# A change to a kernel

A Trainium2 kernel in raw Bass. Each change is traced through the code before it is run; then its result is given, and at the end why.

## The inputs

From the reference program:

~~~python
kernel_name = 'mk_flamingo_gated_d1_seqx_r4_2958f5'
~~~

The reference program's inputs, by name, type and shape:

~~~text
x: float32 [16, 256, 256]
ctx_1024: float32 [16, 256, 256]
g_xattn: float32 [1]
g_ffn: float32 [1]
L0_xattn_igate_w: float32 [8, 768]
L0_xattn_igate_b: float32 [8]
L0_xattn_fgate_w: float32 [8, 768]
L0_xattn_fgate_b: float32 [8]
L0_xattn_ln_scale: float32 [256]
L0_ffn_gate_w: float32 [256, 8]
L0_ffn_ew1: float32 [8, 256, 512]
L0_ffn_ew2: float32 [8, 256, 512]
L0_ffn_ew3: float32 [8, 512, 256]
L0_ffn_sw1: float32 [256, 512]
L0_ffn_sw2: float32 [256, 512]
L0_ffn_sw3: float32 [512, 256]
~~~

## The kernel

This version passes the check below. Parts that the changes do not touch are left out, as marked.

~~~python
import math
from contextlib import ExitStack
import concourse.bass as bass
from concourse import mybir
F32 = mybir.dt.float32
F16 = mybir.dt.float16
BF16 = mybir.dt.bfloat16
I32 = mybir.dt.int32
U32 = mybir.dt.uint32
ALU = mybir.AluOpType
ACT = mybir.ActivationFunctionType
AX = mybir.AxisListType
P = 128
# ... lines 14 to 20 left out
def wait_from(eng, sem, value):
    if isinstance(value, int) and value <= 0:
        return
    eng.wait_ge(sem, value)
class Steps:
    def __init__(self, eng, sem, base=0):
        self.eng, self.sem, self.base, self.n = eng, sem, base, 0
# ... lines 28 to 37 left out
def looped(eng, unroll, first, end, step):
    with eng.Fori(0, (end - first) // unroll) as i:
        for u in range(unroll):
            step(unroll * i + (first + u), (first + u) % unroll, i + (first + u) // unroll)
def within(b, lag, batches):
    return not isinstance(b, int) or 0 <= b - lag < batches
def flamingo_block(nc, x, ctx_in, g_xattn, g_ffn, igate_w, igate_b, fgate_w, fgate_b, ln_scale,
                   gate_w, ew1, ew2, ew3, sw1, sw2, sw3, out):
    B, S, D = x.shape
    NH = igate_w.shape[0]
    DH = D // NH
    VW = DH + 1
    E = gate_w.shape[1]
    HID = ew1.shape[2]
    TPB = S // P
    TT = B * TPB
# ... lines 54 to 57 left out
    assert BH == P and DH == 32 and HID == 4 * P and TPB == 2
    QK_SCALE = DH ** -0.5
    HSIDE = TPB * (NH // 2) * (DH + 1)
    KH = HID // P
    PIECE = C * HID
    PIECES = 3 * (E + 1)
    TOP = 2
    NT = (TOP * TT * P + E * (P - 1)) // P
# ... lines 66 to 71 stand in the diff
            return stack.enter_context(nc.sbuf_tensor(name, shape, dt))
        def sem(name):
            return es.enter_context(nc.semaphore(name))
# ... lines 75 to 77 left out
        qk = nc.dram_tensor("qk_split", [B, 2, 2, NH, DH, S], F16, kind="Internal").ap()
        slots = nc.dram_tensor("slots", [FILL * (B - 2) * P, ROW // 2], U32, kind="Internal").ap()
        slots_h = slots.bitcast(F16)
        slots_k = slots.rearrange("(k p) w -> p k w", p=P)
        am = nc.dram_tensor("gate_parts", [3, 2, BH, S], BF16, kind="Internal").ap()
        ident = sb("ident", [P, P], F32)
        ident_h = sb("ident_h", [P, P], F16)
# ... lines 85 to 90 left out
        xr = xr_w[:].bitcast(F16)
        rg = sb("rg", [P, C, E], F32)
        rg16 = sb("rg16", [P, 2, C, E], F16)
        half = sb("half", [P, TT], F32)
# ... lines 95 to 103 left out
        early = ExitStack()
        with early:
            shared_pieces = sb("shared_pieces", [P, 3, 2, PIECE], F16, early)
# ... lines 107 to 112 left out
            ks = sb("ks", [P, 2, NH, S], F16, early)
            qs = sb("qs", [P, 2, NH, S], F16, early)
            a_rows = sb("a_rows", [P, 2, NH, S], BF16, early)
            m_rows = sb("m_rows", [P, 2, NH, S], BF16, early)
            loading = ExitStack()
            with loading:
# ... lines 119 to 122 left out
                gw = sb("gw", [P, 2, 2, C, 2 * NH], F16, loading)
                gw_tmp = sb("gw_tmp", [P, C, 2 * NH], F32, loading)
                split = sb("split", [P, 4, 2, 2, C, S], F16, loading)
                g_tok = sb("g_tok", [P, TPB, 2, BH], F32, loading)
                am32 = sb("am32", [P, 2, S], F32, loading)
                am_r = sb("am_r", [P, 2, S], F32, loading)
                am_p = sb("am_p", [P, 3, 2, S], BF16, loading)
            ones, zf, zt, lf, cs, nd, en_h = (xr_w[:, k, 0:S].bitcast(F32) for k in range(7))
# ... lines 131 to 142 left out
            xn = sb("xn", [P, 2, TPB, D], F32, early)
        w16 = sb("w16", [P, PIECES, 2, PIECE], F16)
        xt = sb("xt", [P, 4, 2 * C, P], F16)
        slot_xt = sb("slot_xt", [P, 4, 2 * C, P], F16)
        slot_i = sb("slot_i", [P, TOP, TT], U32)
        tile_e = sb("tile_e", [P, NT], I32)
# ... lines 149 to 186 stand in the diff
        hid_x = [turning[:, 2 + k].rearrange("p (c s) -> p c s", s=P) for k in range(2)]
        meta = xr_w[:, :, D:ROW // 2].bitcast(F32)
        gates_ps = ps[:, 4, :].rearrange("p (t g n) -> p t g n", t=TPB, g=2)
# ... lines 190 to 192 left out
        consts, pool_step, half_set = sem("consts"), sem("pool_step"), sem("half_set")
# ... lines 194 to 202 left out
        dve_step, x_stats_done, division, residual_added = (
            sem(n) for n in ("dve_step", "x_stats_done", "division", "residual_added"))
        heads_in = [sem(f"heads_in{u}") for u in range(2)]
        arg_ready, s_ready, decay_ready, c_ready, h_ready, h_read = (
            sem(n) for n in ("arg_ready", "s_ready", "decay_ready", "c_ready", "h_ready", "h_read"))
# ... lines 208 to 214 left out
        row_normal, row_hi, row_lo = sem("row_normal"), sem("row_hi"), sem("row_lo")
# ... lines 216 to 226 left out
        piece_hi, piece_lo = sem("piece_hi"), sem("piece_lo")
        up1, up2, silu, hid_ready, hid_hi, hid_lo, down_done = (
            sem(n) for n in ("up1", "up2", "silu", "hid_ready", "hid_hi", "hid_lo", "down_done"))
        y_ready, y_out = sem("y_ready"), sem("y_out")
# ... lines 231 to 233 left out
        def _(sp):
# ... lines 235 to 264 left out
            def load_piece(src, slot):
                sp.dma_start(stage[:, slot], src).then_inc(stage_in[slot], 16)
            def expert_piece(e, m):
                w, chunks = ((ew1, C), (ew2, C), (ew3, KH))[m]
                return w[at(e)].rearrange("e (c p) n -> p (e c) n", c=chunks)
            sw_pieces = [w.rearrange("(c p) n -> p c n", p=P) for w in (sw1, sw2, sw3)]
            for k in range(2):
                load_piece(sw_pieces[k], k)
# ... lines 273 to 277 left out
            def turn_rows(b, u):
                sp.wait_ge(row_lo, b + 1)
                if not isinstance(b, int) or b > 1:
                    sp.wait_ge(logits_done, TPB * (b - 1))
                sp.sem_inc(turn_order, 1)
                for t in range(TPB):
                    sp.dma_start_transpose(slot_xt[:, 2 * u + t],
                                           xr[:, at(TPB * b + t), 0:2 * D].rearrange("p o d -> p (o d)")
                                           ).then_inc(row_turned[2 * u + t], 16)
            def turn_pair(m, q, last_use=None):
                if not isinstance(m, int) or m > 1:
                    sp.wait_ge(up2, 2 * m - 2)
                    sp.sem_inc(turn_order, 1)
                for t in range(TPB):
                    sp.dma_start_transpose(xt[:, 2 * q + t],
                                           xr[:, at(TPB * m + t), 0:2 * D].rearrange("p o d -> p (o d)")
                                           ).then_inc(xt_in[2 * q + t], 16)
# ... lines 295 to 300 stand in the diff
                    load_piece(sw_pieces[2], 0)
                if 2 < b < 5:
                    sp.wait_ge(piece_lo, b - 1)
                    load_piece(expert_piece(0, b - 3), b % 2)
# ... lines 305 to 311 stand in the diff
            for b in range(B - 2, B):
# ... lines 313 to 332 stand in the diff
                wait_from(sp, up2, TT + k - 3)
                sp.sem_inc(turn_order, 1)
                sp.dma_start_transpose(slot_xt[:, u], slots_h[at(P * k, P), 0:2 * D]).then_inc(slot_xt_in[u], 16)
            def turn_hid(k, u):
                sp.wait_ge(hid_lo, TT + k + 1)
                sp.sem_inc(turn_order, 1)
                if not isinstance(k, int) or k > 1:
                    sp.wait_ge(down_done, TT + k - 1)
                sp.sem_inc(turn_order, 1)
# ... lines 342 to 348 stand in the diff
            for k in range(4):
                turn_and_load(k, k, 0)
            looped(sp, 4, 4, NT - 7, turn_and_load)
            for k in range(NT - 7, NT - 4):
                turn_and_load(k, k % 4, k // 4)
            for k in range(NT - 4, NT):
                turn_hid(k, k)
            for p in range(2):
                sp.wait_ge(added[p], 16 * ((NT + 1 - p) // 2))
        @block.gpsimd
        def _(pool):
            order = Steps(pool, pool_step)
            order.then(nc.gpsimd.memset(ident[:], 0.0))
            order.then(nc.gpsimd.affine_select(out=ident[:], in_=ident[:], compare_op=ALU.not_equal, fill=1.0,
# ... lines 363 to 365 left out
            order.then(nc.gpsimd.affine_select(out=causal[:], in_=causal[:], compare_op=ALU.is_ge, fill=MASKED,
# ... lines 367 to 370 left out
            order.then(nc.gpsimd.affine_select(out=earlier[:], in_=earlier[:], compare_op=ALU.is_ge, fill=0.0,
# ... lines 372 to 374 left out
            nc.gpsimd.iota(pad_row[:, D + E:D + E + 1].bitcast(I32), pattern=[[0, 1]], base=TT * P,
                           channel_multiplier=1).then_inc(pad_set, 1)
            order.then(nc.gpsimd.memset(meta, 0.0))
            nc.gpsimd.iota(xr_w[:, :, D + E:D + E + 1].bitcast(I32), pattern=[[P, TT], [0, 1]], base=0,
                           channel_multiplier=1).then_inc(meta_set, 1)
            nc.gpsimd.memset(eps[:], LN_EPS)
            nc.gpsimd.memset(half[:], -0.5).then_inc(half_set, 1)
# ... lines 382 to 390 left out
            def reciprocal_root(n, tiles):
                pool.wait_ge(var_ready, n)
                nc.gpsimd.tensor_tensor(rstd[:, tiles], small[:, 6, tiles], half[:, tiles], ALU.pow).then_inc(rstd_ready, 1)
# ... lines 394 to 397 left out
            def scale(b, slot):
# ... lines 399 to 402 left out
                nc.gpsimd.tensor_tensor(h_scale[:, slot], h_scale[:, slot], half[:, 0:TPB], ALU.pow).then_inc(h_std, 1)
                pool.wait_ge(h_std, b + 1)
                nc.gpsimd.tensor_tensor(h_shift[:, slot], h_shift[:, slot], h_scale[:, slot], ALU.mult).then_inc(h_rstd, 1)
            def residual(b, slot):
# ... lines 407 to 411 left out
                nc.gpsimd.tensor_tensor(x_n, x_n, h_n, ALU.add).then_inc(residual_added, 1)
            def x1_factors(b, slot):
# ... lines 414 to 418 left out
                nc.gpsimd.tensor_tensor(x1_scale[:, slot], x1_scale[:, slot], half[:, 0:TPB], ALU.pow).then_inc(x1_std, 1)
                pool.wait_ge(x1_std, b + 1)
                nc.gpsimd.tensor_tensor(x1_shift[:, slot], x1_shift[:, slot], x1_scale[:, slot], ALU.mult).then_inc(x1_rstd, 1)
            def row_low(b, slot):
                pool.wait_ge(row_hi, b + 1)
                rows = xr[:, at(TPB * b, TPB)]
                nc.gpsimd.tensor_tensor(rows[:, :, D:2 * D], xn[:, slot], rows[:, :, 0:D], ALU.subtract).then_inc(row_lo, 1)
# ... lines 426 to 436 left out
            looped(pool, 2, 4, B, finish)
            for b in range(B, B + 4):
                finish(b, b % 2, 0)
            def number(dst, columns, pattern, base):
                order.then(nc.gpsimd.iota(count_i[:, 0:columns], pattern=pattern, base=base, channel_multiplier=0))
                order.then(nc.gpsimd.tensor_copy(dst, count_i[:, 0:columns]))
            number(rev[:], E, [[-1, E]], E)
            number(thresh[:], TT, [[P, TT]], 0)
            number(count_f[:], NT, [[1, NT]], 0)
            order.then(nc.gpsimd.iota(pairs_i[:], pattern=[[16, (NT + 1) // 2], [0, 2]], base=-16, channel_multiplier=0))
            order.then(nc.gpsimd.tensor_copy(pairs_f[:], pairs_i[:]))
            nc.gpsimd.memset(ones_t[:], 1.0).then_inc(numbers, 1)
# ... lines 449 to 452 left out
            for k in range(TOP):
# ... lines 454 to 459 left out
            def add_rows(k, u, i):
                pool.wait_ge(ye_ready, k + 1)
                if not isinstance(k, int) or k > 2:
                    earlier_adds = pool.value_load(adds_before[0:1, at(k)], min_val=16, max_val=16 * NT)
# ... lines 464 to 473 left out
            looped(pool, 4, 4, NT - 3, add_rows)
            for k in range(NT - 3, NT):
                add_rows(k, k % 4, k // 4)
        @block.scalar
        def _(act):
# ... lines 479 to 491 left out
            def high(b, u, i):
# ... lines 493 to 496 left out
                nc.scalar.activation(split[:, u % 4, 0, 0], ps[:, p], ACT.Copy).then_inc(hi_ready, 1)
                act.wait_ge(k_tr, b + 1)
                nc.scalar.activation(split[:, u % 4, 1, 0], ps[:, 2 + p], ACT.Copy).then_inc(hi_ready, 1)
                act.wait_ge(c_in[u], 16 * i + 16)
                nc.scalar.activation(v_ext[:, at(TPB * b, TPB), :, 0:DH],
                                     c_raw[:, u].rearrange("p t (h d) -> p t h d", h=NH), ACT.Copy).then_inc(v_ready, 1)
                if not isinstance(b, int) or b > 0:
# ... lines 504 to 522 left out
            def normal_rows(b, slot):
                act.wait_ge(x1_rstd, b + 1)
                wait_from(act, row_lo, b - 1)
                for t in range(TPB):
                    last = nc.scalar.activation(xn[:, slot, t], xs[:, at(TPB * b + t)].rearrange("p o d -> p (o d)"),
                                                ACT.Identity, bias=x1_shift[:, slot, t:t + 1],
                                                scale=x1_scale[:, slot, t:t + 1])
                last.then_inc(row_normal, 1)
                act.wait_ge(row_normal, b + 1)
                nc.scalar.activation(xr[:, at(TPB * b, TPB), 0:D], xn[:, slot], ACT.Copy).then_inc(row_hi, 1)
            def piece_high(k, slot, turn):
                act.wait_ge(stage_in[slot], 16 * turn + 16)
                piece = shared_pieces[:, k, 0] if isinstance(k, int) and k < 3 else w16[:, at(k), 0].rearrange(
                    "p o n -> p (o n)")
                nc.scalar.activation(piece, stage[:, slot], ACT.Copy, scale=W_SCALE).then_inc(piece_hi, 1)
            def decays_and_normal(b, u, i):
                for pair in range(NH // 2):
                    decays(NH // 2 * b + pair, pair % 2)
                    if pair == 1 and within(b, 4, B):
                        normal_rows(b - 4, u)
                    if pair == 2 and within(b, 2, B):
                        normal_heads(b - 2, u)
                if isinstance(b, int) and 1 <= b < 4:
                    piece_high(b - 1, (b - 1) % 2, (b - 1) // 2)
            for b in range(6):
                decays_and_normal(b, b % 2, 0)
            looped(act, 2, 6, B, decays_and_normal)
            def gate_silu(n, p):
# ... lines 551 to 560 stand in the diff
                e = act.value_load(tile_e[0:1, at(k)], min_val=0, max_val=E - 1)
                act.wait_ge(down_done, TT + k + 1)
                act.wait_ge(slot_meta_in[u], 16 * i + 16)
                if isinstance(k, int) and k == 0:
                    act.wait_ge(y_out, 16 * B)
                if not isinstance(k, int) or k > 1:
                    act.wait_ge(added[u % 2], 32 * i + 16 * (u // 2))
                nc.scalar.activation(y[:, u % 2], ps[:, 4 + u % 2, 0:D], ACT.Copy,
                                     scale=slot_meta[:, u, 0:E].bitcast(F32)[:, at(e)]).then_inc(ye_ready, 1)
                if ahead:
# ... lines 571 to 596 stand in the diff
                if not isinstance(k, int) or k > 1:
                    act.wait_ge(hid_turned[u % 2], 32 * i + 16 * (u // 2))
                nc.scalar.activation(hid_s[u % 2][:, 0:HID], hid[:], ACT.Copy).then_inc(hid_hi, 1)
            def expert_step(k, u, i):
                gate_silu(TT + k, u % 2)
                split_high(k, u, i)
                if not isinstance(k, int) or k > 1:
                    expert_y(k - 2, (u - 2) % 4, i if u > 1 else i - 1, True)
            act.wait_ge(piece_lo, PIECES)
            act.wait_ge(scattered, 16 * TOP * TT)
# ... lines 607 to 610 left out
            looped(act, 4, 4, NT - 3, expert_step)
            for k in range(NT - 3, NT):
                expert_step(k, k % 4, k // 4)
            for k in range(NT - 2, NT):
                expert_y(k, k % 4, k // 4, False)
        @block.vector
        def _(dve):
            order = Steps(dve, dve_step)
            def layer_stats(tiles):
# ... lines 620 to 622 left out
                nc.vector.tensor_tensor(s[:, 1], me, mo, ALU.subtract)
# ... lines 624 to 628 left out
            def gate_weights():
# ... lines 630 to 636 left out
                nc.vector.tensor_tensor(gw[:, :, 1], gw_sum[:], gw[:, :, 0], ALU.subtract).then_inc(gw_ready, 1)
# ... lines 638 to 642 left out
            for first, end in ((0, B // 2), (B // 2, B)):
                looped(dve, 4, first, end, x_stats)
# ... lines 645 to 648 left out
            def queries(b, u, i):
                p = u % 2
                wait_from(dve, q_tr, b - 1)
                for t in range(TPB):
                    n = TPB * b + t
                    last = nc.vector.tensor_scalar(qn[:, p, t], xs[:, at(n)].rearrange("p o d -> p (o d)"),
                                                   mean[:, at(n)], rstd[:, at(n)], ALU.subtract, ALU.mult)
                last.then_inc(qn_ready, 1)
            def low(b, u, i):
                p = u % 2
                for w in range(2):
                    dve.wait_ge(hi_ready, 2 * b + w + 1)
                    nc.vector.tensor_tensor(split[:, u, w, 1].rearrange("p c s -> p (c s)"), ps[:, 2 * w + p],
                                            split[:, u, w, 0].rearrange("p c s -> p (c s)"),
                                            ALU.subtract).then_inc(lo_ready, 1)
# ... lines 664 to 670 left out
            looped(dve, 4, 4, B - 4, queries_and_low)
# ... lines 672 to 684 left out
            ig, fg = ps[:, 5, 0:S], ps[:, 5, S:2 * S]
# ... lines 686 to 689 left out
            order.then(nc.vector.tensor_tensor(lf[:], zf[:], zt[:], ALU.subtract))
# ... lines 691 to 697 left out
            order.then(nc.vector.tensor_tensor(am32[:], am_r[:], am_p[:, 1], ALU.subtract))
# ... lines 699 to 701 left out
            nc.vector.tensor_scalar(en[:].rearrange("p t n -> p (t n)"), ps[:, 6, 0:S], DEN_EPS, None,
# ... lines 703 to 708 left out
            def mix(n, pair, j):
                q = pair % 2
                if j == 0:
                    dve.wait_ge(decay_ready, n + 1)
                    wait_from(dve, h_ready, n - 3)
# ... lines 714 to 716 left out
            def divide(b, slot, side, part):
# ... lines 718 to 720 left out
                if part == 0:
                    dve.wait_ge(h_ready, 2 * (m + 1))
# ... lines 723 to 732 left out
                else:
# ... lines 734 to 736 left out
                    if not isinstance(b, int) or b > 1:
                        dve.wait_ge(residual_added, b - 1)
# ... lines 739 to 750 left out
            def residual_stats(b, slot, t):
                if t == 0:
                    dve.wait_ge(residual_added, b + 1)
                    wait_from(dve, x1_mv_ready, b - 1)
                done = nc.vector.bn_stats(x1_bn[:, slot, t], xs[:, at(TPB * b + t)].rearrange("p o d -> p (o d)"))
                if t == TPB - 1:
                    done.then_inc(x1_stats, 1)
# ... lines 758 to 761 left out
            def piece_low(k, slot):
                dve.wait_ge(piece_hi, k + 1)
                w = shared_pieces[:, k] if isinstance(k, int) and k < 3 else w16[:, at(k)].rearrange("p o g n -> p (o g) n")
                nc.vector.scalar_tensor_tensor(w[:, 1], stage[:, slot], W_SCALE, w[:, 0], ALU.mult,
                                               ALU.subtract).then_inc(piece_lo, 1)
            def mix_and_finish(b, u, i):
                for k in range(NH):
                    if k == 1 and within(b, 2, B):
                        dve.wait_ge(h_read, 2 * (b - 1))
                    if k == 2 and within(b, 2, B):
                        dve.wait_ge(h_stats, b - 1)
                    if k == 7 and within(b, 3, B):
                        dve.wait_ge(x1_stats, b - 2)
                        wait_from(dve, x1_rstd, b - 4)
                    if within(b, 0, B):
                        mix(NH // 2 * b + k // 2, k // 2, k % 2)
                    if within(b, 1, B):
                        divide(b - 1, 1 - u, k // 4, k % 4)
                    if within(b, 2, B):
                        if k == 1:
                            head_stats(b - 2, u)
                        if k == 2:
                            head_mean_var(b - 2, u)
                    if within(b, 3, B):
                        if k == 3:
                            residual_stats(b - 3, 1 - u, 0)
                        if k == 5:
                            residual_stats(b - 3, 1 - u, 1)
                        if k == 7:
# ... lines 791 to 800 stand in the diff
            by_expert = lambda a: a.unsqueeze(1).broadcast_to([P, TT, E])
            def pick(k, values, best):
                order.then(nc.vector.tensor_reduce(top[:, best], values[:], AX.X, ALU.max))
                order.then(nc.vector.tensor_tensor(tmp[:], values[:], by_tile(top[:, best]), ALU.is_equal))
                order.then(nc.vector.tensor_tensor(tmp[:], tmp[:], by_expert(rev[:]), ALU.mult))
                order.then(nc.vector.tensor_reduce(top[:, 2], tmp[:], AX.X, ALU.max))
                order.then(nc.vector.tensor_tensor(hot[:, k], tmp[:], by_tile(top[:, 2]), ALU.is_equal))
            def read_logits():
                dve.wait_ge(logits_done, TT)
                dve.wait_ge(numbers, 1)
                lg_t = lg[:].rearrange("p (b t) e -> p b t e", t=TPB)
# ... lines 812 to 816 left out
            def first_choice():
                read_logits()
                pick(0, lg, 0)
                order.then(nc.vector.scalar_tensor_tensor(lg[:], hot[:, 0], -3e38, lg[:], ALU.mult, ALU.add))
            def second_choice():
                pick(1, lg, 1)
                nc.vector.tensor_tensor(hot_b[:], hot[:, 0], hot[:, 1], ALU.add).then_inc(hot_ready, 1)
                nc.vector.tensor_tensor(top[:, 3], top[:, 1], top[:, 0], ALU.subtract).then_inc(gap_ready, 1)
            def softmax_weights():
                dve.wait_ge(gap_exp, 1)
                order.then(nc.vector.tensor_scalar(top[:, 5], top[:, 4], 1.0, None, ALU.add))
                order.then(nc.vector.reciprocal(top[:, 6], top[:, 5]))
                order.then(nc.vector.tensor_scalar(top[:, 6], top[:, 6], gains[:, 1:2], None, ALU.mult))
                order.then(nc.vector.tensor_tensor(top[:, 7], top[:, 4], top[:, 6], ALU.mult))
            def expert_weights():
                order.then(nc.vector.tensor_tensor(tmp[:], hot[:, 0], by_tile(top[:, 6]), ALU.mult))
                order.then(nc.vector.tensor_tensor(pos[:], hot[:, 1], by_tile(top[:, 7]), ALU.mult))
                dve.wait_ge(meta_set, 1)
                nc.vector.tensor_tensor(meta[:, :, 0:E], tmp[:], pos[:], ALU.add).then_inc(meta_set, 1)
            def routing_ranks():
# ... lines 837 to 839 left out
                for e in range(E):
                    last = nc.vector.tensor_tensor_scan(cum[:, :, e], ones_t[:], totals[:, :, e], 0.0, ALU.mult, ALU.add)
                order.then(last)
                order.then(nc.vector.tensor_tensor(pos[:], cum[:], totals, ALU.subtract))
                order.then(nc.vector.tensor_tensor(pos[:], pos[:], before, ALU.add))
            def expert_starts():
                order.then(nc.vector.tensor_tensor(fill[:], cum[:, TT - 1, :].unsqueeze(2).broadcast_to([P, E, TT]),
                                                   thresh[:].unsqueeze(1).broadcast_to([P, E, TT]), ALU.is_gt))
                order.then(nc.vector.tensor_reduce(per_e[:, 0], fill[:], AX.X, ALU.add))
                order.then(nc.vector.tensor_tensor_scan(per_e[:, 1], ones_t[:, 0:E], per_e[:, 0], 0.0, ALU.mult, ALU.add))
                order.then(nc.vector.tensor_tensor(per_e[:, 2], per_e[:, 1], per_e[:, 0], ALU.subtract))
                order.then(nc.vector.tensor_scalar(per_e[:, 3], per_e[:, 2], float(P), None, ALU.mult))
                order.then(nc.vector.tensor_tensor(pos[:], pos[:], by_expert(per_e[:, 3]), ALU.add))
            def pick_slot(k):
                order.then(nc.vector.tensor_tensor(tmp[:], pos[:], hot[:, k], ALU.mult))
                order.then(nc.vector.tensor_reduce(slot_f[:, k], tmp[:], AX.X, ALU.add))
            def both_slots():
                pick_slot(0)
                pick_slot(1)
                nc.vector.tensor_copy(slot_i[:], slot_f[:]).then_inc(routed, 1)
            def routing_tiles():
                order.then(nc.vector.tensor_tensor(past[:], count_f[:].unsqueeze(2).broadcast_to([P, NT, E]),
                                                   per_e[:, 1].unsqueeze(1).broadcast_to([P, NT, E]), ALU.is_ge))
                order.then(nc.vector.tensor_reduce(tile_f[:], past[:], AX.X, ALU.add))
                order.then(nc.vector.tensor_scalar(tile_f[:], tile_f[:], float(E - 1), None, ALU.min))
                nc.vector.tensor_copy(tile_e[:], tile_f[:]).then_inc(routed, 1)
                order.then(nc.vector.tensor_tensor(past[:], past[:], per_e[:, 0].unsqueeze(1).broadcast_to([P, NT, E]),
                                                   ALU.mult))
                order.then(nc.vector.tensor_reduce(first_f[:, 0], past[:], AX.X, ALU.add))
                nc.vector.tensor_tensor(first_f[:, 1], first_f[:, 0], count_f[:], ALU.is_equal)
                order.then(nc.vector.tensor_scalar(first_f[:, 2], count_f[:], per_e[:, 1, E - 1:E], None, ALU.is_ge))
                order.then(nc.vector.tensor_tensor(first_f[:, 0], first_f[:, 1], first_f[:, 2], ALU.max))
                nc.vector.scalar_tensor_tensor(adds_before[:], first_f[:, 0], 16.0, pairs_f[:, 1:NT + 1], ALU.mult,
                                               ALU.add).then_inc(routed, 1)
            def hid_product(n, p):
                dve.wait_ge(silu, n + 1)
# ... lines 876 to 919 stand in the diff
                nc.vector.tensor_tensor(hid_s[u % 2][:, HID:2 * HID], hid[:], hid_s[u % 2][:, 0:HID],
                                        ALU.subtract).then_inc(hid_lo, 1)
# ... lines 922 to 929 stand in the diff
            for k in range(NT - 3, NT):
                expert_step(k, k % 4, k // 4)
        @block.tensor
        def _(pe):
# ... lines 934 to 949 left out
            def turn(b, u, i):
                p = u % 2
                wait_from(pe, lo_ready, 2 * b - 2)
                for done, src, bank in ((q_tr, qn[:, p], p), (k_tr, c_raw[:, u], 2 + p)):
# ... lines 954 to 957 left out
                    for t in range(TPB):
                        for c in range(C):
                            last = nc.tensor.transpose(ps[:, bank, S * c + P * t:S * c + P * (t + 1)],
                                                       src[:, t, P * c:P * (c + 1)], ident[:])
                    last.then_inc(done, 1)
                if not isinstance(b, int) or b > 0:
# ... lines 964 to 967 left out
            for g in range(2):
                for t in range(TPB):
                    last = nc.tensor.transpose(ps[:, 5, S * g + P * t:S * g + P * (t + 1)], g_tok[:, t, g, :], ident[:])
# ... lines 971 to 981 left out
            def exponents(b, u, turn, pair):
# ... lines 983 to 986 left out
                for j in range(2):
                    h = 2 * pair + j
                    bank = ps[:, 2 * q + j]
                    nc.tensor.matmul(bank[:, 0:S], a_rows[:, u, h, 0:P], m_rows[:, u, h, :], start=True, stop=False,
                                     skip_group_check=True)
                    nc.tensor.matmul(bank[:, S:S + P], a_rows[:, u, h, P:S], m_rows[:, u, h, P:S], start=False,
# ... lines 993 to 997 left out
            def scores(b, u, pair):
                n = NH // 2 * b + pair
                for j in range(2):
                    h = 2 * pair + j
                    wait_from(pe, c_ready, 2 * n - 1 + j)
                    nc.tensor.matmul(ps[:, 4 + j, 0:S], ks[:, u, h, 0:P], qs[:, u, h, :], start=True, stop=True)
                    nc.tensor.matmul(ps[:, 4 + j, S:S + P], ks[:, u, h, P:S], qs[:, u, h, P:S], start=True,
                                     stop=True).then_inc(s_ready, 1)
            def heads(b, pair, logits_of=None):
# ... lines 1007 to 1021 left out
                last.then_inc(h_ready, 1)
            def logits(b, slot, turn, t):
                pe.wait_ge(row_turned[2 * slot + t], 16 * turn + 16)
                if isinstance(b, int) and b == 0:
                    pe.wait_ge(rg_ready, 1)
                terms = [(c, a, g) for c in range(C) for a, g in SPLIT]
                for k, (c, a, g) in enumerate(terms):
                    last = nc.tensor.matmul(ps[:, 6 + t, at(LOGITS + E * b, E)], slot_xt[:, 2 * slot + t, C * a + c],
# ... lines 1030 to 1036 stand in the diff
                        exponents(*ahead)
                    if pair >= 2 or not first:
                        heads(b if pair >= 2 else b - 1, (pair - 2) % (NH // 2), done)
                    if ahead:
# ... lines 1041 to 1047 left out
                for u in range(2):
                    attend(2 * i + u, u, i)
            attend(B - 2, 0, B // 2 - 1)
            attend(B - 1, 1, B // 2 - 1, last=True)
# ... lines 1052 to 1058 stand in the diff
            def ranks():
                pe.wait_ge(hot_ready, 1)
                nc.tensor.matmul(ps[:, 4, 0:TT * E], earlier[:], hot_b[:].rearrange("p t e -> p (t e)"), start=True,
                                 stop=True)
                nc.tensor.matmul(ps[:, 4, TT * E:2 * TT * E], ones_b[:], hot_b[:].rearrange("p t e -> p (t e)"), start=True,
                                 stop=True).then_inc(ranks_done, 1)
            def up_pair(n, p, q, w):
                wait_from(pe, hid_ready, n - 1)
                for m, done in ((0, up1), (1, up2)):
                    for jj in range(2):
                        j = 2 * p + jj
                        terms = [(c, a, g) for c in range(C) for a, g in ((0, 0), (1, 0), (0, 1))]
                        for k, (c, a, g) in enumerate(terms):
                            last = nc.tensor.matmul(ps[:, 2 * m + p, S * jj:S * (jj + 1)],
                                                    w[m][:, g, HID * c + P * j:HID * c + P * (j + 1)],
                                                    xt[:, 2 * q:2 * q + 2, C * a + c],
                                                    start=k == 0, stop=k == len(terms) - 1)
                    last.then_inc(done, 1)
            def down_pair(n, p, w):
                pe.wait_ge(hid_lo, n + 1)
                terms = [(jj, a, g) for jj in range(2) for a, g in SPLIT]
                for t in range(TPB):
# ... lines 1081 to 1087 stand in the diff
            def up(n, p, piece, x_t):
                wait_from(pe, hid_ready, n - 1)
                for m, done in ((0, up1), (1, up2)):
                    terms = [(c, a, g) for c in range(C) for a, g in SPLIT]
                    for k, (c, a, g) in enumerate(terms):
                        w = w16[:, at(piece + m), g, HID * c:HID * (c + 1)].rearrange("p o n -> p (o n)")
                        last = nc.tensor.matmul(ps[:, 2 * m + p], x_t[:, D * a + P * c:D * a + P * (c + 1)], w,
                                                start=k == 0, stop=k == len(terms) - 1)
                    last.then_inc(done, 1)
            def down(n, piece, h_t, bank=5):
                terms = [(c, a, g) for c in range(KH) for a, g in SPLIT]
                for k, (c, a, g) in enumerate(terms):
                    w = w16[:, at(piece + 2), g, D * c:D * (c + 1)].rearrange("p o n -> p (o n)")
                    last = nc.tensor.matmul(ps[:, bank, 0:D], h_t[:, HID * a + P * c:HID * a + P * (c + 1)], w,
                                            start=k == 0, stop=k == len(terms) - 1)
                last.then_inc(down_done, 1)
# ... lines 1104 to 1110 left out
            sw = [shared_pieces[:, k] for k in range(3)]
            def shared_step(n, u, i):
                m, p, q = 2 * i + u // 2, u % 2, u // 2
                if p == 0:
# ... lines 1115 to 1135 stand in the diff
                pe.reg_load(expert_of[u], tile_e[0:1, at(k)])
            def pieces_of(u):
                return 3 + 3 * pe.snap(expert_of[u], min_val=0, max_val=E - 1)
            def expert_step(k, u, i):
# ... lines 1140 to 1147 stand in the diff
                    down_expert(k - 2, (u - 2) % 4, i if u > 1 else i - 1, pieces_of((u - 2) % 4))
            pe.wait_ge(routed, 2)
            load_expert(0, 0)
            pe.wait_ge(piece_lo, PIECES)
            for k in range(4):
                expert_step(k, k, 0)
            looped(pe, 4, 4, NT - 3, expert_step)
            for k in range(NT - 3, NT):
                expert_step(k, k % 4, k // 4)
            for k in range(NT - 2, NT):
# ... lines 1158 to 1161 left out
def kernel(**inputs):
# ... lines 1163 to 1168 left out
    for name in _INS:
        a = _np.ascontiguousarray(inputs[name])
        arrays[f"in_{name}_dram"] = a
        args.append(nc.dram_tensor(f"in_{name}_dram", a.shape, _mybir.dt.from_np(a.dtype), kind="ExternalInput").ap())
    b, s, d = inputs['x'].shape
# ... lines 1174 to 1177 left out
~~~

## The check

Each version is built for the chip and then run in the instruction-level simulator with its race detector on. The run must end, and the outputs must be finite and agree with the reference within bounds. A version can fail by a data race, a semaphore race, a deadlock, NaN or inf, wrong values, a read of memory that it has not written, or a refusal by the build. The simulator fills memory that was never written with NaN and refuses most reads of bytes that still belong to an earlier tile. The race detector takes semaphore waits and drains, with what follows from them, as order. Queue order serves between TensorE's matmuls and transposes, except in the row-tile case below; on another engine it does not order a compute instruction's write after an earlier compute instruction's read, whatever the distance. It also counts as data races, when nothing orders them, two engines on one PSUM bank and 32-partition quadrant, reads included; two matmuls from different row tiles of one tiling mode into one bank and quadrant; and two Pool instructions in which different Q7 cores both read or both write the same 16 partitions, the cores being counted from each operand's start partition. A wait on an engine's compute instruction covers its earlier compute instructions. Most reads of SBUF or PSUM bytes last written under another tensor's name are refused, padding included.

## Change 1, to the kernel above

~~~diff
--- before.py
+++ after.py
@@ -66,6 +66,8 @@
     FILL = -(-NT // (B - 2))
     ROW = 2 * D + 32
     LOGITS = 272
+    LAG = 5
+    FIRST = 6
     es = ExitStack()
     with es:
         def sb(name, shape, dt, stack=es):
@@ -149,38 +151,36 @@
         adds_before = sb("adds_before", [P, NT], I32)
         act_g = sb("act_g", [P, HID], F32)
         hid = sb("hid", [P, HID], F32)
-        hid_t = sb("hid_t", [P, 2, HID], F16)
+        hid_t = sb("hid_t", [P, 2, 2, HID], F16)
         y = sb("y", [P, 2, D], F32)
-        routing = ExitStack()
-        with routing:
-            lg = sb("lg", [P, TT, E], F32, routing)
-            hot = sb("hot", [P, TOP, TT, E], BF16, routing)
-            hot_b = sb("hot_b", [P, TT, E], BF16, routing)
-            pos = sb("pos", [P, TT, E], F32, routing)
-            spare = w16[:, PIECES - 3:PIECES].rearrange("p k g n -> p (k g n)").bitcast(F32)
-            room = [0]
-            def scratch(shape):
-                size = math.prod(shape)
-                flat = spare[:, room[0]:room[0] + size]
-                room[0] += size
-                return flat if len(shape) == 1 else flat.rearrange(
-                    "p (a b) -> p a b" , b=shape[1])
-            cum = scratch([TT, E])
-            top = scratch([8, TT])
-            slot_f = scratch([TOP, TT])
-            per_e = scratch([4, E])
-            past = scratch([NT * E // 2]).bitcast(BF16).rearrange("p (n e) -> p n e", e=E)
-            tile_f = scratch([NT])
-            count_i = scratch([NT]).bitcast(I32)
-            count_f = scratch([NT])
-            pairs_i = scratch([NT + 1]).bitcast(I32)
-            pairs_f = scratch([NT + 1])
-            first_f = scratch([3, NT])
-            rev = scratch([E])
-            thresh = scratch([TT])
-            ones_t = scratch([TT])
-            tmp = scratch([TT * E]).rearrange("p (t e) -> p t e", e=E)
-            fill = lg[:].rearrange("p t e -> p (t e)").rearrange("p (e t) -> p e t", e=E)
+        spare = w16[:, PIECES - 3:PIECES].rearrange("p k g n -> p (k g n)").bitcast(F32)
+        room = [0]
+        def scratch(shape):
+            size = math.prod(shape)
+            flat = spare[:, room[0]:room[0] + size]
+            room[0] += size
+            return flat if len(shape) == 1 else flat.rearrange(
+                "p (a b) -> p a b" , b=shape[1])
+        cum = scratch([TT, E])
+        lg = scratch([TT, E])
+        pos = scratch([TT, E])
+        hot = scratch([TOP * TT * E // 2]).bitcast(BF16).rearrange("p (k t e) -> p k t e", k=TOP, e=E)
+        hot_b = scratch([TT * E // 2]).bitcast(BF16).rearrange("p (t e) -> p t e", e=E)
+        top = scratch([8, TT])
+        slot_f = scratch([TOP, TT])
+        per_e = scratch([4, E])
+        past = scratch([NT * E // 2]).bitcast(BF16).rearrange("p (n e) -> p n e", e=E)
+        tile_f = scratch([NT])
+        count_i = scratch([NT]).bitcast(I32)
+        count_f = scratch([NT])
+        pairs_i = scratch([NT + 1]).bitcast(I32)
+        pairs_f = scratch([NT + 1])
+        first_f = scratch([3, NT])
+        rev = scratch([E])
+        thresh = scratch([TT])
+        ones_t = scratch([TT])
+        tmp = scratch([TT * E]).rearrange("p (t e) -> p t e", e=E)
+        fill = lg[:].rearrange("p t e -> p (t e)").rearrange("p (e t) -> p e t", e=E)
         slot_meta = sb("slot_meta", [P, 4, ROW // 2 - D], U32)
         turning = stage[:].rearrange("p k n -> p (k n)").bitcast(F16).rearrange("p (k n) -> p k n", k=4)
         hid_s = [turning[:, k] for k in range(2)]
@@ -295,6 +295,8 @@
             sp.wait_ge(pad_set, 1)
             for b in range(2, 6):
                 load_heads(b, b % 2, b // 2)
+                if b == 5:
+                    turn_rows(0, 0)
                 fill_slots(b)
                 if b == 2:
                     sp.wait_ge(piece_lo, 1)
@@ -305,7 +307,7 @@
             def load_and_turn(b, u, i):
                 load_heads(b, u, i)
                 fill_slots(b)
-                turn_rows(b - 6, u)
+                turn_rows(b - LAG, (u - LAG) % 2)
             for b in range(6, 8):
                 load_and_turn(b, b % 2, b // 2)
             looped(sp, 2, 8, B - 2, load_and_turn)
@@ -313,20 +315,24 @@
                 load_and_turn(b, b % 2, b // 2)
             for m in range(2):
                 turn_pair(m, m)
-            for b in range(B - 6, B):
+            for b in range(B - LAG, B - 2):
                 turn_rows(b, b % 2)
+            turn_pair(2, 0)
+            turn_rows(B - 2, 0)
+            turn_pair(3, 1)
+            turn_rows(B - 1, 1)
             def store_shared(m):
                 sp.wait_ge(y_ready, m + 1)
                 sp.dma_start(out_v[:, at(TPB * m, TPB)], y[:]).then_inc(y_out, 16)
-            def next_piece(n):
-                if n < PIECES - 4:
-                    sp.wait_ge(piece_lo, n + 3)
-                    load_piece(expert_piece((n + 1) // 3, (n + 1) % 3), n % 2)
-            for n in range(1, TT - 1):
+            def next_piece(k):
+                sp.wait_ge(piece_lo, k - 1)
+                load_piece(expert_piece((k - 3) // 3, (k - 3) % 3), k % 2)
+            for n in range(4, TT):
                 if n % 2 == 0:
-                    store_shared(n // 2 - 1)
-                next_piece(n)
-                if n % 2 == 1 and n // 2 + 2 < B:
+                    store_shared(n // 2 - 2)
+                if 6 <= n <= PIECES:
+                    next_piece(n - 1)
+                if n % 2 == 1 and 3 < n // 2 + 2 < B:
                     turn_pair(n // 2 + 2, n // 2 % 2)
             sp.wait_ge(scattered, 16 * TOP * TT)
             def load_rows(k, u, i):
@@ -342,7 +348,8 @@
                 sp.dma_start_transpose(hid_x[u % 2], hid_s[u % 2]).then_inc(hid_turned[u % 2], 16)
             for k in range(4):
                 load_rows(k, k, 0)
-            store_shared(B - 1)
+            for m in range(B - 2, B):
+                store_shared(m)
             def turn_and_load(k, u, i):
                 turn_hid(k, u)
                 load_rows(k + 4, u, i + 1)
@@ -551,10 +558,10 @@
                 act.wait_ge(up1, n + 1)
                 wait_from(act, hid_ready, n)
                 nc.scalar.activation(act_g[:], ps[:, p], ACT.Silu, scale=1.0 / W_SCALE).then_inc(silu, 1)
-            def hid_high(n):
+            def hid_high(n, p):
                 act.wait_ge(hid_ready, n + 1)
-                wait_from(act, down_done, n)
-                nc.scalar.activation(hid_t[:, 0], hid[:], ACT.Copy).then_inc(hid_hi, 1)
+                wait_from(act, down_done, n - 1)
+                nc.scalar.activation(hid_t[:, p, 0], hid[:], ACT.Copy).then_inc(hid_hi, 1)
             def load_meta(k, u):
                 act.dma_start(slot_meta[:, u], slots[at(P * k, P), D:ROW // 2]).then_inc(slot_meta_in[u], 16)
             def expert_y(k, u, i, ahead=True):
@@ -571,26 +578,25 @@
                     load_meta(k + 2, (u + 2) % 4)
             def shared_step(n, p, i):
                 gate_silu(n, p)
-                hid_high(n)
-                if not isinstance(n, int) or 1 <= n < PIECES - 2:
-                    piece_high(n + 2, p, i + 1)
+                hid_high(n, p)
+                if not isinstance(n, int) or FIRST <= n < PIECES + 3:
+                    piece_high(n - 3, 1 - p, i - 2 + p)
             normal_rows(B - 4, 0)
             normal_heads(B - 2, 0)
+            normal_rows(B - 3, 1)
             act.wait_ge(h_ready, NH // 2 * B)
             shared_step(0, 0, 0)
             normal_heads(B - 1, 1)
-            normal_rows(B - 3, 1)
+            normal_rows(B - 2, 0)
+            shared_step(1, 1, 0)
+            normal_rows(B - 1, 1)
             act.wait_ge(residual_added, B)
-            shared_step(1, 1, 0)
-            normal_rows(B - 2, 0)
-            shared_step(2, 0, 1)
-            normal_rows(B - 1, 1)
-            for n in range(3, 7):
+            for n in range(2, 7):
                 shared_step(n, n % 2, n // 2)
             act.wait_ge(gap_ready, 1)
             nc.scalar.activation(top[:, 4], top[:, 3], ACT.Exp, scale=1.0 / W_SCALE).then_inc(gap_exp, 1)
-            looped(act, 2, 7, PIECES - 2, shared_step)
-            for n in range(PIECES - 2, TT):
+            looped(act, 2, 7, PIECES + 2, shared_step)
+            for n in range(PIECES + 2, TT):
                 shared_step(n, n % 2, n // 2)
             def split_high(k, u, i):
                 act.wait_ge(hid_ready, TT + k + 1)
@@ -791,10 +797,11 @@
                             residual_mean_var(b - 3, 1 - u)
                 if isinstance(b, int) and 1 <= b < 4:
                     piece_low(b - 1, (b - 1) % 2)
+            mix_and_finish(0, 0, 0)
             dve.wait_ge(rg_in, 16 * C)
             order.then(nc.vector.tensor_scalar(rg16[:, 0], rg[:], W_SCALE, None, ALU.mult))
             nc.vector.scalar_tensor_tensor(rg16[:, 1], rg[:], W_SCALE, rg16[:, 0], ALU.mult, ALU.subtract).then_inc(rg_ready, 1)
-            for b in range(4):
+            for b in range(1, 4):
                 mix_and_finish(b, b % 2, b // 2)
             looped(dve, 2, 4, B, mix_and_finish)
             by_tile = lambda a: a.unsqueeze(2).broadcast_to([P, TT, E])
@@ -876,44 +883,41 @@
                 dve.wait_ge(up2, n + 1)
                 wait_from(dve, hid_lo, n)
                 nc.vector.tensor_tensor(hid[:], act_g[:], ps[:, 2 + p], ALU.mult).then_inc(hid_ready, 1)
-            def hid_low(n):
+            def hid_low(n, p):
                 dve.wait_ge(hid_hi, n + 1)
-                nc.vector.tensor_tensor(hid_t[:, 1], hid[:], hid_t[:, 0], ALU.subtract).then_inc(hid_lo, 1)
+                nc.vector.tensor_tensor(hid_t[:, p, 1], hid[:], hid_t[:, p, 0], ALU.subtract).then_inc(hid_lo, 1)
             def shared_y(m):
                 dve.wait_ge(down_done, TPB * m + TPB)
                 wait_from(dve, y_out, 16 * m)
                 nc.vector.scalar_tensor_tensor(y[:], ps[:, 5].rearrange("p (t d) -> p t d", t=TPB), gains[:, 1:2],
                                                xs[:, at(TPB * m, TPB)], ALU.mult, ALU.add).then_inc(y_ready, 1)
             def shared_step(n, p, half, between=None):
+                if p == 0 and (not isinstance(n, int) or n >= 4):
+                    shared_y(half - 2)
                 hid_product(n, p)
-                if p == 0 and (not isinstance(n, int) or n > 0):
-                    shared_y(half - 1)
-                hid_low(n)
-                if not isinstance(n, int) or 1 <= n < PIECES - 2:
-                    if isinstance(n, int) and n == 1:
-                        dve.wait_ge(residual_added, B)
-                        dve.wait_ge(h_ready, NH // 2 * B)
-                    piece_low(n + 2, p)
+                hid_low(n, p)
+                if not isinstance(n, int) or FIRST <= n < PIECES + 3:
+                    piece_low(n - 3, 1 - p)
                 if between:
                     between()
             mix_and_finish(B, 0, 0)
+            mix_and_finish(B + 1, 1, 0)
             shared_step(0, 0, 0)
-            mix_and_finish(B + 1, 1, 0)
             shared_step(1, 1, 0)
             mix_and_finish(B + 2, 0, 0)
             shared_step(2, 0, 1)
             shared_step(3, 1, 1)
-            shared_step(4, 0, 2, first_choice)
-            shared_step(5, 1, 2, second_choice)
-            shared_step(6, 0, 3, routing_ranks)
-            shared_step(7, 1, 3, expert_starts)
-            shared_step(8, 0, 4, both_slots)
-            shared_step(9, 1, 4, softmax_weights)
-            shared_step(10, 0, 5, expert_weights)
-            shared_step(11, 1, 5, routing_tiles)
-            shared_step(12, 0, 6)
-            looped(dve, 2, 13, PIECES - 2, shared_step)
-            for n in range(PIECES - 2, TT):
+            shared_step(4, 0, 2)
+            shared_step(5, 1, 2, first_choice)
+            shared_step(6, 0, 3, second_choice)
+            shared_step(7, 1, 3, routing_ranks)
+            shared_step(8, 0, 4, expert_starts)
+            shared_step(9, 1, 4, both_slots)
+            shared_step(10, 0, 5, softmax_weights)
+            shared_step(11, 1, 5, expert_weights)
+            shared_step(12, 0, 6, routing_tiles)
+            looped(dve, 2, 13, PIECES + 2, shared_step)
+            for n in range(PIECES + 2, TT):
                 shared_step(n, n % 2, n // 2)
             def split_low(k, u):
                 dve.wait_ge(hid_hi, TT + k + 1)
@@ -922,8 +926,8 @@
             def expert_step(k, u, i):
                 hid_product(TT + k, u % 2)
                 split_low(k, u)
-                if isinstance(k, int) and k == 0:
-                    shared_y(B - 1)
+                if isinstance(k, int) and k < 3 and k % 2 == 0:
+                    shared_y(B - 2 + k // 2)
             for k in range(4):
                 expert_step(k, k, 0)
             looped(dve, 4, 4, NT - 3, expert_step)
@@ -1030,7 +1034,7 @@
                                             rg16[:, g, c, :], start=k == 0, stop=k == len(terms) - 1)
                 last.then_inc(logits_done, 1)
             def attend(b, u, i, first=False, last=False):
-                done = (b - 6, u, i - 3) if not isinstance(b, int) or b > 5 else None
+                done = (b - LAG, 1 - u, i - 3 + u) if not isinstance(b, int) or b >= LAG else None
                 for pair in range(NH // 2):
                     ahead = (b, u, i, pair + 1) if pair < NH // 2 - 1 else None if last else (b + 1, 1 - u, i + u, 0)
                     if ahead:
@@ -1052,7 +1056,7 @@
             for pair in (2, 3):
                 heads(B - 1, pair)
             def late_logits(b):
-                if b == B - 6:
+                if b == B - LAG:
                     pe.wait_ge(h_read, 2 * B)
                 for t in range(TPB):
                     logits(b, b % 2, b // 2, t)
@@ -1081,7 +1085,7 @@
                     for k, (jj, a, g) in enumerate(terms):
                         j = 2 * p + jj
                         last = nc.tensor.matmul(ps[:, 5, D * t:D * (t + 1)],
-                                                hid_t[:, a, S * jj + P * t:S * jj + P * (t + 1)],
+                                                hid_t[:, p, a, S * jj + P * t:S * jj + P * (t + 1)],
                                                 w[2][:, g, D * j:D * (j + 1)], start=p == 0 and t == 0 and k == 0,
                                                 stop=p == 1 and k == len(terms) - 1, skip_group_check=True)
                 last.then_inc(down_done, 1)
@@ -1115,21 +1119,24 @@
                     for t in range(TPB):
                         pe.wait_ge(xt_in[2 * q + t], 16 * i + 16)
                 up_pair(n, p, q, sw)
-                if not isinstance(n, int) or n > 0:
-                    if p == 1:
-                        wait_from(pe, y_ready, m)
-                    down_pair(n - 1, 1 - p, sw)
+                if not isinstance(n, int) or n > 1:
+                    if p == 0:
+                        wait_from(pe, y_ready, m - 1)
+                    down_pair(n - 2, p, sw)
             pe.wait_ge(piece_lo, 3)
-            for n in range(4):
-                shared_step(n, n, 0)
-                if n < 3:
-                    late_logits(B - 6 + n)
-            for n in range(4, 8):
-                if n < 7:
-                    late_logits(B - 7 + n)
+            late_logits(B - 5)
+            shared_step(0, 0, 0)
+            late_logits(B - 4)
+            shared_step(1, 1, 0)
+            late_logits(B - 3)
+            shared_step(2, 2, 0)
+            late_logits(B - 2)
+            shared_step(3, 3, 0)
+            shared_step(4, 0, 1)
+            late_logits(B - 1)
+            for n in range(5, 8):
                 shared_step(n, n % 4, 1)
-                if n == 6:
-                    ranks()
+            ranks()
             looped(pe, 4, 8, TT, shared_step)
             expert_of = [pe.alloc_register(f"expert_of{u}") for u in range(4)]
             def load_expert(k, u):
@@ -1140,8 +1147,10 @@
                 up_expert(k, u, i, pieces_of(u))
                 if not isinstance(k, int) or k < NT - 1:
                     load_expert(k + 1, (u + 1) % 4)
-                if isinstance(k, int) and k == 0:
-                    down_pair(TT - 1, 1, sw)
+                if isinstance(k, int) and k < 2:
+                    if k == 0:
+                        pe.wait_ge(y_ready, B - 1)
+                    down_pair(TT - 2 + k, k, sw)
                 elif not isinstance(k, int) or k > 1:
                     if isinstance(k, int) and k == 3:
                         pe.wait_ge(y_ready, B)
~~~

### Trace

Step 1, hunks in order.
- Constants LAG=5 and FIRST=6.
- hid_t gains a slot dimension. The routing stack goes, and lg, pos, hot and hot_b move into `spare`, the last three pieces of w16.
- SP: turn_rows(0,0) moves to b==5, the slot becomes (u-LAG)%2, the tail mixes turn_pair and turn_rows, next_piece is renumbered, store_shared lags by 2, and two stores follow the first load_rows.
- Scalar: hid_high gets slot p and waits down_done n-1; piece_high takes n-3; the rows at the tail are reordered.
- Vector: mix_and_finish(0) comes before rg16; shared_y lags by 2; piece_low takes n-3; routing moves one step later; shared_y(B-2) and shared_y(B-1) move into expert steps 0 and 2.
- PE: logits lag 5, down_pair lags 2, late logits are reordered, ranks come after step 7, and the last two down_pairs fall in expert steps 0 and 1.

Step 2, sizes. BH == P, DH == 32 and S == 256 fit NH=8, D=256, C=2, B=16, TT=32, HID=512. E=8 is inferred; it gives PIECES=27 and NT=71. Spare holds 3*2*1024 halves, or 3072 fp32. The scratch sum is 4*256 (cum, lg, pos, hot) +128+256+64+32+284+71*3+72*2+213+8+32+32+256 = 2686, so it fits. hid_t grows 2 KiB while 3.5 KiB of routing space goes, so space is no concern.

Step 3, do expert pieces overwrite live scratch? Pieces 24 to 26 are written at n=27 to 29. Routing's last scratch read is at vector step 12, and the scalar's n=27 waits `act.wait_ge(hid_ready, n + 1)`, which follows it. PE's read of hot_b precedes ranks_done. The first piece into w16 (k=3, n=6) waits up1 7; PE step 6 follows late_logits(B-1), whose rows needed row_lo 16, so pool's last read of xn is over.

Step 4, piece slots. At n=6, `piece_high(n - 3, 1 - p, i - 2 + p)` gives k=3, slot 1, turn 1. At n=7 it gives k=4, slot 0, turn 2. At n=29 it gives k=26, slot 0, turn 14-2+1=13, equal to 26//2. SP loads k=5 at n=6 after piece_lo 4, which is piece 3 finished in slot 1. The last load, k=26, is at n=27. All agree.

Step 5, logits lag. At attend(5), u=1 and i=2: batch 0, slot 0, turn 0. b=6 gives batch 1, slot 1, turn 0; b=7 gives batch 2, slot 0, turn 1. SP's (u-LAG)%2 agrees. Row 0 needs normal_rows(0) in the scalar's step 4, before attend(5) is needed. The hidden part of heads() cannot be checked.

Step 6, SP tail. turn_rows(13) waits logits_done 24, met by late_logits(11), PE's first. turn_pair(2) waits up2 2, from step 1. turn_rows(14) waits row_lo 15 and logits_done 26; late_logits(12) is before step 1. turn_pair(3) waits up2 4, from step 3; turn_rows(15) waits logits_done 28, from late_logits(13). normal_rows(14) needs mix_and_finish(B+1), which the vector engine now runs before shared_step(0). No cycle.

Step 7, down pipeline. PE step n issues down(n-2) after hid_lo n-1. hid_high(n) waits down_done n-1, which covers down(n-2) in the same hid_t slot. At n=4 PE waits y_ready 1; the vector engine's shared_y(0) waits down_done 2, from PE step 3. Bank 5 is refilled only after its read. y at m=4 waits y_out 64, from store 3 at SP n=10. This closes.

Step 8, the end of the shared phase. The SP loop `for n in range(4, TT)` makes its last store at n=30, store_shared(13). After four load_rows comes
`for m in range(B - 2, B): store_shared(m)`
which waits y_ready 15 and then y_ready 16. Only after that does `turn_and_load(0, 0, 0)` run turn_hid(0). Can both y_ready counts be reached before turn_hid(0)?

y_ready 15: vector expert_step(0) runs hid_product(32), then split_low(0), then shared_y(14). split_low(0) waits hid_hi 33, from split_high(0), which has no hid_turned wait for k=0. shared_y(14) waits down_done 30, from PE step 31, and y_out 224, from store 13. So it arrives, and store 14 goes out.

y_ready 16: shared_y(15) is issued at k=2, by `if isinstance(k, int) and k < 3 and k % 2 == 0: shared_y(B - 2 + k // 2)`, after `split_low(k, u)` in that step. split_low(2) waits `dve.wait_ge(hid_hi, TT + k + 1)`, hid_hi 35. The counts are 32 from hid_high and one from each split_high, so 35 needs split_high(2).

split_high(2) is guarded by `if not isinstance(k, int) or k > 1: act.wait_ge(hid_turned[u % 2], 32 * i + 16 * (u // 2))`. With u=2 and i=0 this is hid_turned[0] >= 16. The only printed increment of hid_turned[0] that could come is `sp.dma_start_transpose(hid_x[u % 2], hid_s[u % 2]).then_inc(hid_turned[u % 2], 16)` in turn_hid(0).

Thus SP waits for y_ready 16 at store_shared(15); the vector engine waits at split_low(2) for hid_hi 35; the scalar engine waits in split_high(2) for hid_turned[0] 16; SP would give that only after store_shared(15). The cycle closes.

Step 9, can anything break it? Each queue waits in program order, and the Trainium skill's architecture page says each engine has its own instruction stream, joined to the others only by semaphores. PE cannot help: down(31) at k=1 supplies down_done 32, but shared_y(15) is still behind split_low(2). The old code stored only m=15 here, with its shared_y in expert step 0, before any hid_turned wait; the two-step lag put it past one.

Step 10, weighing. Scratch overlay, piece numbering, logits lag and hid_t slots all close, and no earlier race is seen on the printed lines. The cycle among SP, vector and scalar in expert step 2 is certain on every schedule. The forecast is a hang once the shared phase is over, before the expert outputs are complete.

Verdict before the run: it deadlocks (chance of passing: 3 in 100).

### Result

The version failed with a data race.

~~~text
RaceCondition: Single-core race (core 0)
WRITE(w16) without proper synchronization with prior op READ(xn) which is Pool instruction #207, but this WRITE is only synchronized with Pool instructions through #206.
Prior Instruction I-1032 :  PL TensorTensor wait:S[row_hi]>=15 out=[dt.float16@xr_set+15488:[[17408, 128], [544, 2], [1, 256]]] in=[dt.float32@xn_set:[[1024, 128], [1, 512]], dt.float16@xr_set+15232:[[17408, 128], [544, 2], [1, 256]]] op=AluOpType.subtract  update:S[row_lo]++1
Current Instruction I-1035 :  PL Iota out=[dt.int32@w16_set+26435:[[27648, 128], [1, 8]]] pattern=[[-1, 8]] base=8 channel_multiplier=0  update:S[pool_step]++1
~~~

## Trying a fix

The write is the first iota of `number(rev[:], E, [[-1, E]], E)`. `count_i` starts at 24576 + 1859 = 26435 in `w16`, 896 words later than before, because `lg`, `pos`, `hot` and `hot_b` now precede it; there it overlies freed `xn`. The reading instruction, whose output is at `xr_set+15488`, is `row_low(14)`: 28 * 544 + 256. `normal_rows(15)` waits `row_lo` 14, so the `row_hi` 16 that Pool then awaits orders only `row_low(13)`. Step 3 weighed piece writes, not this one. A wait can cover both last `row_low` reads; placed before the first number, it also covers every later scratch write and keeps the overlay. Separately, the cycle of step 8 is real: with SP's order kept, `shared_y(15)` must run before `split_low(2)`.

~~~diff
--- before.py
+++ after.py
@@ -448,4 +448,5 @@
                 order.then(nc.gpsimd.iota(count_i[:, 0:columns], pattern=pattern, base=base, channel_multiplier=0))
                 order.then(nc.gpsimd.tensor_copy(dst, count_i[:, 0:columns]))
+            pool.wait_ge(row_lo, B)
             number(rev[:], E, [[-1, E]], E)
             number(thresh[:], TT, [[P, TT]], 0)
@@ -927,6 +928,6 @@
                 hid_product(TT + k, u % 2)
                 split_low(k, u)
-                if isinstance(k, int) and k < 3 and k % 2 == 0:
-                    shared_y(B - 2 + k // 2)
+                if isinstance(k, int) and k < 2:
+                    shared_y(B - 2 + k)
             for k in range(4):
                 expert_step(k, k, 0)
~~~

`row_lo` reaches 16 from Pool's own earlier instructions, so the new wait ends and orders both reads of `xn`. `shared_y(15)` now follows `split_low(1)`: it needs `down_done` 32, from PE expert step 1, and `y_out` 240, from store 14. Neither needs `hid_turned`, so SP can store 15 and reach `turn_hid(0)`. The main risk is another overlay race behind left-out lines; the printed counts agree, which outweighs it. Chance of passing: 83 in 100.

The patched version passed the check.

The passing run confirms that both faults are gone in the simulator, though not on a chip. The patch cures them and keeps the overlay and the two-step lag. Only the pair was tested, so neither hunk is proven alone. "orders only `row_low(13)`" is too narrow: `normal_rows(15)` also waits `x1_rstd` 16, so `x1_factors(15)` is ordered too. That `finish` issues every `row_low` rests on left-out lines. Pool's numbering now waits for the last `row_low`.

## Why change 1 failed

By the check's rule, queue order on Pool does not order a write after an earlier read. What protected these lines before was an offset: without the 896 added words `count_i` stood at 963. `xn` slot 0 spans 512 words, so to reach 1859 it begins no lower than 1348, and the old place was clear of it.

Likely only the checker objects to this pair: by the Trainium skill's page GPSIMD Engine Reference, a core starts an instruction after its share of the one before, and both operands use all 128 partitions, so each core keeps to its own. If so, the first hunk only satisfies the check, while the second removes a cycle that a chip would meet too. Not run on a chip.

The second fault has its own rule: an engine must not place the signal that another engine awaits behind a wait which that other engine, directly or through a third, releases only after it has had that signal. Before the change `shared_y(B - 1)` stood in expert step 0, ahead of any `hid_turned` wait.

The trace in hindsight. Step 2 added the scratch to 2686 words and asked only whether it fitted, not whose bytes the moved names now cover. Step 3 came close: it noted that by `row_lo` 16 Pool's last read of `xn` is over, but applied that only to expert pieces written after PE step 6. Pool's own writes come right after the `finish` loop. Step 10's claims that the scratch overlay closes and that "no earlier race is seen on the printed lines" are therefore false.

The cycle of step 8 follows from the printed waits, but no run showed it: the race stopped the check first. The patched version does not have it, since it issues `shared_y(B - 2 + k)` for k below 2, so the last falls before `split_low(2)`. The forecast of a failure was right, the kind of failure wrong.

To carry over. When scratch carved from a reused buffer gains entries, recompute each later offset and check every writer of the moved names, on the same Pool queue too, for a wait on the last readers of the tensor that held those bytes before.
